# A change to a kernel

A Trainium2 kernel in raw Bass. Each change is traced through the code before it is run; then its result is given, and at the end why.

## The inputs

From the reference program:

~~~python
kernel_name = 'mk_decoder_postln_d2_seqx_r4_0ffa7b'
~~~

The reference program's inputs, by name, type and shape:

~~~text
x: float32 [4, 512, 512]
ctx_1024: float32 [4, 512, 256]
L0_attn_input_ln_w: float32 [512]
L0_attn_w_in: float32 [2048, 512]
L0_attn_conv_w: float32 [1024, 1, 4]
L0_attn_conv_b: float32 [1024]
L0_attn_w_x: float32 [160, 1024]
L0_attn_dt_ln_w: float32 [128]
L0_attn_b_ln_w: float32 [16]
L0_attn_c_ln_w: float32 [16]
L0_attn_w_dt: float32 [1024, 128]
L0_attn_b_dt: float32 [1024]
L0_attn_A_log: float32 [1024, 16]
L0_attn_D_skip: float32 [1024]
L0_attn_w_out: float32 [512, 1024]
L0_attn_pre_ff_ln_w: float32 [512]
L0_attn_w_gate: float32 [1408, 512]
L0_attn_w_up: float32 [1408, 512]
L0_attn_w_down: float32 [512, 1408]
L0_xattn_in_proj_w: float32 [512, 256]
L0_xattn_conv_w: float32 [512, 4]
L0_xattn_conv_b: float32 [512]
L0_xattn_x_proj_w: float32 [48, 512]
L0_xattn_dt_proj_w: float32 [512, 16]
L0_xattn_dt_proj_b: float32 [512]
L0_xattn_A_log: float32 [512, 16]
L0_xattn_D: float32 [512]
L0_ffn_gate_weight: float32 [8, 512]
L0_ffn_w_gate: float32 [8, 352, 512]
L0_ffn_w_up: float32 [8, 352, 512]
L0_ffn_w_down: float32 [8, 512, 352]
L0_ffn_sw_gate: float32 [704, 512]
L0_ffn_sw_up: float32 [704, 512]
L0_ffn_sw_down: float32 [512, 704]
L1_attn_w_norm: float32 [512]
L1_attn_w_qkv: float32 [512, 6144]
L1_attn_w_out: float32 [2048, 512]
L1_attn_pm: float32 [2, 32, 16, 64]
L1_xattn_Wq: float32 [128, 256]
L1_xattn_bq: float32 [128]
L1_xattn_Wk: float32 [128, 256]
L1_xattn_bk: float32 [128]
L1_ffn_router_weight: float32 [64, 512]
L1_ffn_router_bias: float32 [64]
L1_ffn_expert_bias: float32 [64, 512]
~~~

## The kernel

This version passes the check below. Parts that the changes do not touch are left out, as marked.

~~~python
import concourse.bass as bass
from concourse import mybir
from contextlib import ExitStack
P = 128
SEQS, TOK, HID = 4, 512, 512
KC = HID // P
TT = TOK // P
DI, NST, RANK, TAPS = 1024, 16, 128, 4
UC = DI // P
CTX, DIB, RANKB = 256, 512, 16
CC = CTX // P
ROWSB = 64
FF = 1408
FA = FF // P
EXP, FE, FS = 8, 352, 704
SHARED = -(-FS // P)
ROUTED = EXP * FE // P
FC = SHARED + ROUTED
TOPK = 2
NBLK = (TOPK * TOK + EXP * (P - 1)) // P
FB = [(i, min(P, FE - i)) for i in range(0, FE, P)]
HIDMAX = FA
HEADS, DH, SEG = 32, 64, 4
FOLDS = HEADS * DH // P
EXR = 64
NSLOT, SLOT = 5, 1024
NHB = 3
BC = 2 * NST
HOP, SLACK, LOAD = 0.15, 0.4, 4.5
EPS, EPS_LN = 1e-6, 1e-5
EPS_SEG = 1.1920929e-07
NEG = -3.0e38
_PACK = [("in_ln", KC), ("pre_ln", KC), ("conv_bA", UC), ("conv_wA", UC * TAPS), ("dt_bA", UC),
# ... lines 34 to 38 left out
COL = {}
PACK = 0
# ... lines 41 to 43 left out
UNITS = 3 * SEQS
PER = {"c_mm": 4, "c_up": 4, "c_conv": 4, "c_u": 4, "c_th": 4, "c_tr": 1, "c_tn": 1, "c_bc": 2,
# ... lines 46 to 49 left out
       "v": 4, "lv": 7, "vpart": 4, "down": 20, "gt": FA + SHARED, "gu": FA + SHARED, "th": FA + SHARED, "sg": FA + SHARED,
       "hid": FA + SHARED, "bx": NBLK, "xe_b": NBLK, "bg": 4 * NBLK, "bth": NBLK, "bsg": NBLK, "bhid": NBLK, "bt": NBLK, "te_b": NBLK,
       "bd": 2 * NBLK, "ye_b": NBLK, "msk": 1, "rank": 1, "pos": 1, "eid": 1, "scat": 16 * TOPK * TT, "gath0": 16 * TT, "gath1": 16 * TT,
       "cy": TT, "cz": TT, "nat": 5, "gz": TT, "g1": TT, "g2": TT, "route": 2, "rt": 21, "ft": 9, "rexp": 1,
       "qk": 2, "qk_sb": 2, "en": TT, "en_max": TT, "en_exp": TT, "en_t": TT, "att": TT,
       "en_rec": TT, "en_sc": TT, "score": 1, "sg_s": 5, "sg_p": 1, "seg_exp": 1, "att_t": 1, "att_sb": 1, "fexp": 1, "wm": 2,
       "wt_t": 1, "wt": 1, "xs": TT, "bn": 2, "y": TT, "res_t": 1}
def banks(b):
    return 4 if b else 2
def span(t, k):
    return (0, FA) if t == "ffn_down" else (0, SHARED)
def plan():
    nodes = {}
    def put(rank, task, engine, us, *after):
        nodes[task, engine] = (rank, us, [a if len(a) == 3 else a + (0,) for a in after if a])
    def chain(rank, task, parts, *after):
        for engine, us in parts:
            put(rank, task, engine, us, *after)
            after = ((task, engine),)
        return after[0]
# ... lines 70 to 101 left out
    for b in range(SEQS):
# ... lines 103 to 109 left out
        chain(60, ("c_bc", b, 0), [("pe", 3.6), ("dve", 2.1)], (("c_th", b, 3), "dve"),
              (("sb", NST * (3 * b - 2) - 1, 0), "dve") if b else None)
        put(20, ("hx_load", b, 0), "act", 0.1, (("p_mm", b - 1, 2 * UC - 1), "pe") if b else None)
        for k in range(KC):
            chain(20, ("p_sq", b, k), [("act", 0.6), ("pe", 0.9)], (("hx_load", b, 0), "act", 6),
                  (("p_sq", b, k - 2), "pe") if k >= 2 else None, (("c_bc", min(b, 1), 0), "dve"),
                  (("p_th", b - 1, UC - 1), "dve") if b else None, (("p_bs", b - 1, 0), "dve") if b else None)
        at = chain(20, ("p_nrm", b, 0), [("act", 2.7), ("dve", 2.9)], (("p_sq", b, KC - 1), "pe"))
        for n in range(UC):
            put(20, ("p_mm", b, n), "pe", 3.6, at, (("p_ev", b, n - banks(b)), "dve") if n >= banks(b) else None,
                (("p_mm", b, n - 1), "pe") if n else None, (("folded", 0, 0), "dve") if b == 1 else None,
                (("p_gz", b - 1, 2 * UC - 4 + n), "dve") if b > 1 and n < 4 else None)
            chain(20, ("p_ev", b, n), [("act", 0.75), ("dve", 2.6)], (("p_mm", b, n), "pe"),
                  (("p_ev", b, n - 1), "act") if n else None,
                  (("p_bb", b - 1, 1), "pe") if b > 1 else None, (("u_out", b - 1, n // 4), "act", 9) if b > 1 else None)
            chain(20, ("p_th", b, n), [("act", 0.6), ("dve", 0.7)], (("p_ev", b, n), "dve"))
            if b and n % 4 == 3:
                put(20, ("u_out", b, n // 4), "act", 0.1, (("p_th", b, n), "dve"))
        put(20, ("p_bc", b, 0), "pe", 3.6, (("p_th", b, UC - 1), "dve"))
        at = chain(20, ("p_bc", b, 1), [("pe", 3.6), ("act", 0.6)], (("p_bc", b, 0), "pe"))
        at = chain(20, ("p_bt", b, 0), [("pe", 0.9), ("act", 2.7), ("dve", 0.75)], at)
        put(20, ("p_bb", b, 0), "pe", 3.6, at)
# ... lines 132 to 135 left out
        for n in range(UC, 2 * UC):
            free = ("p_gz", b, n - banks(b)) if n >= UC + banks(b) else ("p_ev", b, n - banks(b)) if b else ("p_bs", b, 0)
            put(35, ("p_mm", b, n), "pe", 3.6, (free, "dve"), (("p_mm", b, n - 1), "pe"))
            chain(35, ("p_gz", b, n), [("act", 0.6), ("dve", 0.7)], (("p_mm", b, n), "pe"),
                  (("z_out", b - 1, (n - UC) // 4), "act", 9) if b > 1 else None,
                  (("p_gz", b, n - 1), "act") if n > UC else None)
# ... lines 142 to 149 left out
    for k in range(FOLDS):
        put(70, ("fold", 0, k), "pe", 2.8, (("p_gz", 0, 2 * UC - 1), "dve"), (("fold", 0, k - 1), "pe") if k else None)
    put(70, ("folded", 0, 0), "dve", 1.5, (("fold", 0, FOLDS - 1), "pe"))
    for b in range(SEQS):
        at = (("xmix", b - 1, TT - 1), "pe") if b else (("folded", 0, 0), "dve")
# ... lines 155 to 169 left out
        def hidden(kind, chunks, at, us):
            for c in chunks:
                wait = []
                if c - 2 >= chunks[0]:
                    wait.append(((kind + "_ev", b, c - 2), "dve"))
                if kind == "ffn" and b and c < 2:
                    wait.append((("bias_d", b - 1, 0), "dve"))
                put(30, (kind + "_mm", b, c), "pe", 3.6, at, *wait)
                put(30, (kind + "_mu", b, c), "pe", 3.6, ((kind + "_mm", b, c), "pe"))
                at = ((kind + "_mu", b, c), "pe")
                chain(30, (kind + "_ev", b, c), [("act", 0.6), ("dve", us)], ((kind + "_mm", b, c), "pe"),
                      (("c_bc", 1, 0), "dve") if kind == "ffn" and b == c == 0 else None,
                      (("bias_y", b - 1, 0), "dve", 4) if kind == "ffn" and b and c < 2 else None)
                nodes[(kind + "_ev", b, c), "dve"][2].append(at + (0,))
        def blocks(at):
            for j in range(NBLK):
                def first(n, lag=0):
                    put(30, ("bx", b, n), "pe", 1.5, (("bt", b, n - 2), "act") if n >= 2 else (("exp_ev", b, SHARED - 2 + n), "dve"),
                        (("scat", b, 0), "pool", 4.5) if n < 2 else None)
                    put(30, ("bx", b, n), "act", 0.65, (("bx", b, n), "pe"), (("bg", b, 4 * n - 5), "pe") if n >= 2 else None)
                def gates(n, ks):
                    for k in ks:
                        put(30, ("bg", b, 4 * n + k), "pe", 1.35, (("bg", b, 4 * n + k - 1), "pe") if k else (("bx", b, n), "act"),
                            (("bd", b, 2 * n - 3), "act") if n >= 2 and k == 0 else None)
                    if 3 in ks:
                        chain(30, ("bh", b, n), [("act", 0.55), ("dve", 1.1)], (("bg", b, 4 * n + 3), "pe"),
                              (("bt", b, n - 2), "pe") if n >= 2 else None)
                if j == 0:
                    first(0)
                    first(1)
                    gates(0, range(4))
                if j + 1 < NBLK:
                    gates(j + 1, (0, 1))
                put(30, ("bt", b, j), "pe", 1.2, (("bh", b, j), "dve"))
                put(30, ("bt", b, j), "act", 0.55, (("bt", b, j), "pe"), (("bd", b, 2 * j - 3), "pe") if j >= 2 else None)
                if j + 1 < NBLK:
                    gates(j + 1, (2, 3))
                if j + 2 < NBLK:
                    first(j + 2)
                put(30, ("bd", b, 2 * j), "pe", 1.85, (("bt", b, j), "act"))
                put(30, ("bd", b, 2 * j + 1), "pe", 0.95, (("bd", b, 2 * j), "pe"))
                put(30, ("bd", b, 2 * j + 1), "act", 0.75, (("bd", b, 2 * j + 1), "pe"))
            put(30, ("gath", b, 0), "pool", 8, (("bd", b, 2 * NBLK - 1), "act", 4))
            return ("bd", b, 2 * NBLK - 1), "act"
        def downs(kind, lo, hi, *after):
            for k in range(lo, hi):
                put(30, (kind + "_down", b, k), "pe", 3.6, ((kind + "_ev", b, hi - 1), "dve"),
                    ((kind + "_down", b, k - 1), "pe") if k > lo else None, *after)
            put(30, (kind + "_down", b, k), "dve", 2.9, ((kind + "_down", b, k), "pe"))
            return (kind + "_down", b, k), "dve"
        def norm(n, at, us):
            chain(30, ("ln", b, n), [("dve", us + 0.3), ("act", 5.6)], at)
            if n:
                chain(30, ("ln_t", b, n), [("pe", 3.6), ("act", 2.4)], (("ln", b, n), "act", -0.6))
            return ("ln_t" if n else "ln", b, n), "act"
# ... lines 225 to 265 left out
def lender(task):
    t, b, n = task
    if t in ("p_mm", "mix") and n % 2 == 0:
        return t, b, n + 1
    if t in ("p_bc", "p_bb") and n == 0:
        return t, b, 1
    if t == "att_qk" and n == 0:
# ... lines 273 to 277 left out
    if t in ("ffn_down", "exp_down") and (n - span(t, n)[0]) % 2 == 0:
        return t, b, min(n + 1, span(t, n)[1] - 1)
    return task if t in ("c_bc", "fold", "bg", "bd") else None
def schedule():
    nodes = plan()
    spot = {k: i for i, k in enumerate(nodes)}
    left = {k: len(v[2]) for k, v in nodes.items()}
    users = {}
    for k, (_, _, after) in nodes.items():
        for t, e, _ in after:
            users.setdefault((t, e), []).append(k)
    ready = {"pe": [], "act": [], "dve": [], "pool": []}
    for k in nodes:
        if not left[k]:
            ready[k[1]].append((0.0, k))
    free = dict.fromkeys(ready, 0.0)
    end, lent = {}, []
    order = {e: [] for e in ready}
    def start(x):
        at, (task, engine) = x
        if engine == "pe" and lender(task) and len(lent) >= NSLOT:
            at = max(at, end.get((lent[-NSLOT], "pe"), 1e9) + LOAD)
        return max(at, free[engine])
    while any(ready.values()):
        best = {e: min(start(x) for x in r) for e, r in ready.items() if r}
        engine = min(best, key=lambda e: best[e])
        limit = best[engine] + SLACK
        pick = min((x for x in ready[engine] if start(x) <= limit), key=lambda x: (nodes[x[1]][0], spot[x[1]]))
        begin, k = start(pick), pick[1]
        ready[engine].remove(pick)
        if engine == "pe" and lender(k[0]):
            lent.append(lender(k[0]))
        end[k] = free[engine] = begin + nodes[k][1]
        order[engine].append(k[0])
        for u in users.get(k, ()):
            left[u] -= 1
            if not left[u]:
                ready[u[1]].append((max(end[t, e] + lag + HOP for t, e, lag in nodes[u][2]), u))
    return order
SIGNALS = (
# ... lines 318 to 321 left out
    ["h_stat", "h_mm", "h_tr", "h_tstat", "h_bstat", "h_dtm", "b_row", "c_row",
     "h_sq", "h_ln", "h_rstd", "h_up", "h_th", "h_bsq", "dt_abs", "dt_exp", "dt_log", "da",
     "h_xn", "h_tap", "h_conv", "h_u", "h_gz", "h_tn", "h_bcf", "h_bc", "dt_one", "dt_sum", "dt_res", "delta",
     "dbu", "scan", "hc", "skip", "h_done", "firsts", "acc"] +
    ["mm", "gt", "gu", "fold", "folded", "down", "stat", "nat", "res_t", "route", "bx", "bg", "bt", "bd", "rank", "qk", "en", "en_t", "score",
     "att_t", "wt_t",
     "sq", "ln", "rstd", "th", "rexp", "qk_sb", "en_exp", "seg_exp", "att_sb", "fexp", "xs",
     "x1", "xn", "sg", "hid", "xe_b", "bth", "bsg", "bhid", "te_b", "ye_b", "msk", "pos", "eid", "scat", "gath0", "gath1", "cy", "cz",
     "count", "relay", "xb0", "xb1", "yst0", "yst1", "v", "lv", "vpart", "xe", "bst", "shift", "nrm", "gz", "g1", "g2", "rt", "en_max",
     "en_rec", "en_sc", "sg_s", "sg_p", "ft", "wm", "wt", "bn", "y", "resid", "att"])
def build(nc, pack, w_in, w_x, w_bc, w_dt, x_in_w, x_proj_w, x_dt_w, w_out, w_fgu, w_fdn, w_egu, w_edn,
          w_qk, ebias, w_qo, pm, xT, ctxT, out):
    f32, f32r, u32 = mybir.dt.float32, mybir.dt.float32r, mybir.dt.uint32
    ALU, ACT, AX = mybir.AluOpType, mybir.ActivationFunctionType, mybir.AxisListType
    with ExitStack() as ctx:
        def sb(name, shape, dt=f32):
            return ctx.enter_context(nc.sbuf_tensor(name, shape, dt))
        s = {n: ctx.enter_context(nc.semaphore(n)) for n in SIGNALS}
        every = range(min(x.num for x in s.values()), max(x.num for x in s.values()) + 1)
        ps = ctx.enter_context(nc.psum_tensor("ps", [P, 8, 512], f32))
        pk = sb("pk", [P, PACK])
# ... lines 343 to 363 left out
        X = sb("X", [P, KC, TOK])
        V = sb("V", [P, KC, TOK])
        T1 = sb("T1", [P, KC, TOK])
        T2 = sb("T2", [P, KC, TOK])
        R = sb("R", [P, TOK])
        hid = sb("hid", [P, HIDMAX, TOK])
        sm = sb("sm", [P, 76])
        egu = nc.dram_tensor("egu", [EXP, KC, P, 2 * FE], f32).ap()
        xrows = nc.dram_tensor("xrows", [NBLK * P, HID], f32).ap()
        yrows = nc.dram_tensor("yrows", [NBLK * P, HID], f32).ap()
        su = nc.dram_tensor("su", [SEQS, 2, P, 4 * TOK], f32).ap()
        sz = nc.dram_tensor("sz", [SEQS, 2, P, 4 * TOK], f32).ap()
        st = nc.dram_tensor("st", [SEQS, P, TOK], f32).ap()
        sr = nc.dram_tensor("sr", [SEQS, 2 * BC, TOK], f32).ap()
        edn = w_edn.rearrange("c p m -> (c p) m")
        def c(name, i=0, n=1, parts=P):
            return pk[0:parts, COL[name] + i:COL[name] + i + n]
        def dav(i):
            return da[:, i, :].rearrange("p (c t) -> p c t", t=TOK)
        def hbv(i):
            return hb[:, i, :].rearrange("p (c t) -> p c t", t=TOK)
# ... lines 385 to 395 left out
        S = hid[:, 8, :]
        aT = hid[:, 9, :]
        th = T1[:, 0:2, :]
        def ucb(b):
            return hid[:, 0:UC, :] if b else ucv
        def zb(b, g):
            return yg[:, g, :] if b == 0 else X[:, g, :] if g < 4 else T2[:, g - 4, :]
        def tnb(b):
            return T1[:, 0, :] if b else tn[:, :]
        def bcfb(b):
            return R[0:BC, :] if b else bcf[:, :]
        def bcrb(b):
            return T1[0:2 * BC, 1, :].bitcast(f32r) if b else bcr
        def bank(b, n):
            return n % 4 if b else 4 + 2 * (n % 2)
        def yb(b):
            return yb2[:, b % 2]
        def cx(b):
            return hid[:, 0:CC, :] if b < 2 else V[:, 0:CC, :]
        def htc(b):
            return hid[:, 2:4, :] if b < 2 else V[:, 2:4, :]
        at = {"sm": 0, "hid": 0}
        def small(n, home="sm"):
            at[home] += n
            return (sm if home == "sm" else hid[:, 10, :])[:, at[home] - n:at[home]]
        def small3(e, home="sm"):
            return small(TT * e, home).rearrange("p (t e) -> p t e", e=e)
        rm, rw = small3(EXP), small3(2, "hid")
        rs, r4, nmax, esum, shift = (small(TT) for _ in range(5))
        rq = rs
        re, rp, rf, rc = (small3(EXP, "hid") for _ in range(4))
        masks = small(TOPK * TT * EXP, "hid").rearrange("p (k t e) -> p k t e", t=TT, e=EXP)
        ri = small3(EXP, "hid").bitcast(u32)
        smx = small(P, "hid")
        picked = small(TOPK * TT * EXP, "hid")
        nblk, ends, starts, pos = (small(EXP, "hid") for _ in range(4))
        posu = small(EXP, "hid").bitcast(u32)
        eid, eidu, eoff = small(NBLK, "hid"), small(NBLK, "hid").bitcast(u32), small(NBLK, "hid").bitcast(u32)
        fl = hid[:, 6, 0:TT * EXR].rearrange("p (t e) -> p t e", e=EXR)
        fr = hid[:, 6, TT * EXR:2 * TT * EXR].rearrange("p (t e) -> p t e", e=EXR)
        fw = hid[:, 7, 0:TT * EXR].rearrange("p (t e) -> p t e", e=EXR)
        wT = hid[0:EXR, 10, :]
        bn = small3(6)
        mv = sb("mv", [P, TT, 2])
        Aneg = c("A_logA", 0, 12 * NST).rearrange("p (c n) -> p c n", n=NST)
        def wide(ap, n):
            return ap.unsqueeze(1).to_broadcast([ap.shape[0], n, ap.shape[-1]])
        BDk = R[:, 0:128].rearrange("p (c j) -> p c j", j=8)
        BDn = R[:, 128:256].rearrange("p (c j) -> p c j", j=8)
        BDv = T2[:, :, :].rearrange("p a t -> p (a t)").rearrange("p (c m) -> p c m", m=P)
        def of(name, b, v):
            return s[name], PER[name] * b + v
        order = schedule()
        def pieces(e):
            r, end, f, out = SHARED * P + e * FE, SHARED * P + (e + 1) * FE, 0, []
            while r < end:
                cc, m = divmod(r, P)
                w = min(P - m, end - r)
                out.append((cc, m, f, w))
                r, f = r + w, f + w
            return out
        def xb(j):
            return hid[:, 6 + j % 2, :]
        def xt(j):
            return hid[:, 8 + j % 2, :]
        def hb_(j):
            return T1[:, j % 2, 0:FE]
        def ht_(j):
            return X[:, 2 + j % 2, 0:3 * P]
        def yo(j):
            return X[:, j % 2, :]
        def loads():
            fold, n = 0, []
            downs = {}
            for t, b, i in order["pe"]:
                if t == "p_mm" and i % 2 == 0:
                    n.append((w_in[i // 2],) + of("h_mm", b, i + 2))
                elif t == "p_bc" and i == 0:
                    n.append((w_x,) + of("h_tr", b, 1))
                elif t == "p_bb" and i == 0:
                    n.append((w_bc,) + of("h_tr", b, 2))
                elif t == "dt_mm" and i == 0:
                    a = b % 3 - 1
                    n.append((w_dt[:, 512 * a:512 * a + 512] if a >= 0 else x_dt_w, s["h_dtm"], 4 * b + 4))
                    if b == 2:
                        n += [("relay", e, 0) for e in range(EXP)]
                elif t == "c_mm" and i == 0:
                    n.append((x_in_w,) + of("c_mm", b, 4))
                elif t == "c_bc":
                    n.append((x_proj_w,) + of("c_tr", b, 1))
                elif t == "fold":
                    n.append((w_qo[i], s["folded"], i + 1))
                elif t == "mix" and i % 2 == 0:
                    n.append((w_out[i // 2],) + of("mm", b, i // 2 + 1))
                elif t == "ffn_mm":
                    n.append((w_fgu[i],) + of("gu", b, i + 1))
                elif t == "exp_mm":
                    n.append((w_egu[i],) + of("gu", b, FA + i + 1))
                elif t == "bg":
                    j, k = divmod(i, 4)
                    if i == 0:
                        n += [("rows", b, 0), ("rows", b, 1)]
                    if k == 0:
                        n.append(("pick", b, j))
                    elif k == 3 and j + 2 < NBLK:
                        n.append(("rows", b, j + 2))
                    n.append(((k, j),) + of("bg", b, i + 1))
                elif t == "bd":
                    n.append(((4 + i % 2, i // 2),) + of("bd", b, i + 1))
                elif t in ("ffn_down", "exp_down") and (i - span(t, i)[0]) % 2 == 0:
                    lo, hi = span(t, i)
                    w = w_fdn if t == "ffn_down" else w_edn
                    m = min(2, hi - i)
                    src = w[i:i + m].rearrange("c p m -> p c m")
                    if i + m < hi:
                        fold += 1
                        n.append((src, s["fold"], fold))
                    else:
                        n.append((src,) + of("down", b, 4 if t == "ffn_down" else 8))
                elif t == "att_qk" and i == 0:
                    n.append((w_qk,) + of("qk", b, 2))
                elif t == "out":
                    n.append(b)
            return n
        with nc.Block(no_gpsimd_drain=True) as block:
            @block.sync
            def _(sp):
                sp.dma_start(pk[:, :], pack).then_inc(s["pk_in"], 16)
                used, picked_e, picked_r = [], {}, {}
                for item in loads():
                    if isinstance(item, int):
                        for t in range(TT):
                            sp.wait_ge(*of("y", item, t + 1))
                            sp.dma_start(out[item, t * P:(t + 1) * P, :], ynat[:, t, :]).then_inc(s["out_done"], 16)
                        continue
                    if item[0] == "relay":
                        e = item[1]
                        if e == 0:
                            sp.dma_start(eb[:, :], ebias).then_inc(s["eb_in"], 16)
                            sp.dma_start(xrows, edn[0:NBLK * P, :]).then_inc(s["relay"], 16)
                        for cc, m, f, w in pieces(e):
                            for g in range(2):
                                sp.dma_start(egu[e, :, :, g * FE + f:g * FE + f + w].rearrange("k p m -> p k m"),
                                             w_egu[cc].rearrange("p (g k m) -> p g k m", k=KC, m=P)[:, g, :, m:m + w])\
                                    .then_inc(s["relay"], 16)
                        continue
                    if item[0] == "rows":
                        _, b, j = item
                        if j < 2:
                            sp.wait_ge(*of("scat", b, 16 * TOPK * TT))
                        if j >= 2:
                            sp.wait_ge(*of("bx", b, j - 1))
                        elif b:
                            sp.wait_ge(*of("bx", b - 1, NBLK))
                        sp.dma_start(hid[:, 6 + j % 2, :], xrows[j * P:(j + 1) * P, :]).then_inc(s[f"xb{j % 2}"], 16)
                        continue
                    if item[0] == "pick":
                        _, b, j = item
                        if j == 0:
                            sp.wait_ge(*of("eid", b, 1))
                            if b == 0:
                                sp.wait_ge(s["relay"], 16 * (1 + 2 * sum(len(pieces(e)) for e in range(EXP))))
                        picked_e[j % 2] = sp.value_load(eidu[0:1, j:j + 1], min_val=0, max_val=EXP - 1)
                        picked_r[j % 2] = sp.value_load(eoff[0:1, j:j + 1], min_val=0, max_val=(EXP - 1) * FE)
                        continue
                    src, free, value = item
                    if isinstance(src, tuple):
                        part, j = src
                        if part < 4:
                            src = egu[bass.ds(picked_e[j % 2], 1), part, :, :].rearrange("o p m -> p (o m)")
                        else:
                            rows = edn[SHARED * P:, :] if part == 4 else edn[SHARED * P + 2 * P:, :]
                            src = rows[bass.ds(picked_r[j % 2], 2 * P if part == 4 else FE - 2 * P), :]
                            if part == 4:
                                src = src.rearrange("(a p) m -> p a m", p=P)
                    k = len(used)
                    if k >= NSLOT:
                        sp.wait_ge(*used[k - NSLOT])
                    used.append((free, value))
                    shape = src.shape
                    if len(shape) == 3:
                        dst = ring[:, k % NSLOT, 0:shape[1] * shape[2]].rearrange("p (a m) -> p a m", m=shape[2])
                    else:
                        dst = ring[0:shape[0], k % NSLOT, 0:shape[1]]
                    sp.dma_start(dst, src).then_inc(s[f"slot{k % NSLOT}"], 16)
                sp.wait_ge(s["out_done"], 16 * TT * SEQS)
            @block.tensor
            def _(pe):
                used = [0]
                def slot():
                    k = used[0]
                    used[0] += 1
                    pe.wait_ge(s[f"slot{k % NSLOT}"], 16 * (k // NSLOT + 1))
                    return ring[:, k % NSLOT, :]
                cur = {}
                def down(b, k, lo, hi, done):
                    if (k - lo) % 2 == 0:
                        cur["down"] = slot()
                    base = (k - lo) % 2 * HID
                    pe.wait_ge(*of("hid", b, done + hi - lo))
                    for e in range(TT):
                        i = pe.matmul(ps[:, e, :], hid[:, k - lo, e * P:(e + 1) * P], cur["down"][:, base:base + HID],
                                      start=(k == lo), stop=(k == hi - 1 and done > 0))
                        if k == hi - 1:
                            i.then_inc(s["down"], 1)
                    if (k - lo) % 2 == 1 and k < hi - 1:
                        i.then_inc(s["fold"], 1)
                def brow(n):
                    u, m = divmod(n, NST)
                    se, bc = (selr, bcr) if u % 3 else (selx, bcx)
                    pe.matmul(ps[:, 5, :], se[:, m:m + 1].to_broadcast([2 * BC, P]), bc, start=True, stop=True)\
                        .then_inc(s["b_row"], 1)
                for t, b, n in order["pe"]:
                    if t == "p_sq":
                        if n == 0:
                            pe.wait_ge(*of("c_bc", min(b, 1), 2))
                            if b:
                                pe.wait_ge(*of("h_rstd", b - 1, 3))
                        pe.wait_ge(*of("h_sq", b, n + 1))
                        pe.matmul(ps[:, 6, :], ones, ht[:, n % 2, :], start=(n == 0), stop=(n == KC - 1))\
                            .then_inc(s["h_stat"], 1)
                    elif t == "p_mm":
                        if n % 2 == 0:
                            cur["w"] = slot()
# ... lines 620 to 641 left out
                        i.then_inc(s["h_mm"], 1)
                    elif t == "p_bc":
                        if n == 0:
                            cur["x"] = slot()
# ... lines 646 to 717 left out
                    elif t == "sa":
# ... lines 719 to 724 left out
                        pe.matmul(ps[:, 7, :], se[:, NST + m:NST + m + 1].to_broadcast([2 * BC, P]), bc,
                                  start=True, stop=True).then_inc(s["c_row"], 1)
                    elif t == "fold":
                        w = slot()
                        if n == 0:
# ... lines 730 to 787 left out
                    elif t == "bx":
                        pe.wait_ge(s[f"xb{n % 2}"], 16 * (b * ((NBLK + 1 - n % 2) // 2) + n // 2 + 1))
                        if n < 2:
                            pe.wait_ge(*of("hid", b, FA + SHARED - 1 + n))
# ... lines 792 to 796 left out
                    elif t == "bg":
                        j, k = divmod(n, 4)
                        w = slot()
                        if k == 0:
                            pe.wait_ge(*of("xe_b", b, j + 1))
                        pe.matmul(ps[:, 2 * (j % 2), 0:FE], xt(j)[:, k * P:(k + 1) * P], w[:, 0:FE],
                                  start=(k == 0), stop=(k == KC - 1))
                        if k == 0 and j >= 2:
                            pe.wait_ge(*of("ye_b", b, j - 1))
                        pe.matmul(ps[:, 2 * (j % 2) + 1, 0:FE], xt(j)[:, k * P:(k + 1) * P], w[:, FE:2 * FE],
                                  start=(k == 0), stop=(k == KC - 1)).then_inc(s["bg"], 1)
                    elif t == "bt":
# ... lines 809 to 812 left out
                    elif t == "bd":
# ... lines 814 to 817 left out
                        for i, (f, rows) in enumerate(FB):
                            if i // 2 == half:
                                o = i % 2 * HID
                                x = pe.matmul(ps[:, 2 * (j % 2) + 1, :], ht_(j)[0:rows, f:f + P], w[0:rows, o:o + HID],
                                              start=(i == 0), stop=(i == len(FB) - 1))
                        x.then_inc(s["bd"], 1)
                    elif t == "ffn_down":
                        down(b, n, 0, FA, 0)
                    elif t == "exp_down":
                        if n == 0:
                            pe.wait_ge(*of("ye_b", b, NBLK))
                        down(b, n, 0, SHARED, FA)
                    elif t == "res_t":
# ... lines 831 to 934 left out
            def _(act):
                cnt = {"ln": 0, "h_ln": 0}
                def rstd(dst, src, key, eps, parts=P, scale=1.0):
                    pre = "h_" if key == "h" else ""
                    n = cnt[pre + "ln"] = cnt[pre + "ln"] + 1
                    act.preload_act_table_set("natural_log_exp_and_others")
                    act.activation(dst, src, ACT.Ln, bias=c("eps", eps, 1, parts), scale=scale).then_inc(s[pre + "ln"], 1)
                    act.wait_ge(s[pre + "ln"], n)
                    act.activation(dst, dst, ACT.Exp, scale=-0.5).then_inc(s[pre + "rstd"], 1)
                def exps(n):
                    u, m = divmod(n, NST)
                    for k in range(4):
                        i = act.activation(dav(n % 2)[:, k, 1:], dl[:, k, 1:], ACT.Exp,
                                           scale=Aneg[:, (4 * (u % 3 - 1) if u % 3 else UC) + k, m:m + 1])
                    i.then_inc(s["da"], 1)
# ... lines 950 to 962 left out
                for t, b, n in order["act"]:
# ... lines 964 to 1055 left out
                    elif t == "t_load1":
# ... lines 1057 to 1060 left out
                        act.dma_start(bcr.bitcast(f32), sr[b]).then_inc(s["t_in"], 16)
                    elif t == "p_bc" and n:
                        act.wait_ge(*of("h_tr", b, 1))
                        if b > 1:
# ... lines 1065 to 1159 left out
                    elif t == "bh":
                        act.wait_ge(*of("bg", b, 4 * n + 4))
                        if n >= 2:
                            act.wait_ge(*of("bt", b, n - 1))
                        act.activation(hb_(n), ps[:, 2 * (n % 2), 0:FE], ACT.Tanh, scale=0.5).then_inc(s["bth"], 1)
                    elif t == "bt":
                        act.wait_ge(*of("bt", b, n + 1))
# ... lines 1167 to 1169 left out
                    elif t == "bd":
                        j = n // 2
                        act.wait_ge(*of("bd", b, n + 1))
                        done = b * ((NBLK + 1 - j % 2) // 2) + j // 2
                        if done:
                            act.wait_ge(s[f"yst{j % 2}"], 16 * done)
# ... lines 1176 to 1242 left out
            def _(dve):
                def spread(b, n, src):
                    for e in range(TT):
                        i = dve.bn_stats(bn[:, e, :], src[:, e, :])
                    i.then_inc(s["bst"], 1)
                    dve.wait_ge(*of("bst", b, 3 * n + 1))
                    for e in range(TT):
                        i = dve.bn_aggr(mv[:, e, :], bn[:, e, :])
                    i.then_inc(s["bst"], 1)
                    dve.wait_ge(*of("bst", b, 3 * n + 2))
                    dve.tensor_scalar(mv[:, :, 0], mv[:, :, 0], -1.0, None, ALU.mult).then_inc(s["bst"], 1)
                def grow(b, base):
                    for e in range(TT):
                        dve.wait_ge(*of("down", b, base + e + 1))
                        dve.tensor_tensor(nat[:, e, :], ps[:, e, :], nat[:, e, :], ALU.add).then_inc(s["vpart"], 1)
# ... lines 1258 to 1261 left out
                def stage(name, i):
                    steps[name] += 1
                    i.then_inc(s[name], 1)
                    dve.wait_ge(s[name], steps[name])
                def step(i):
                    stage("rt", i)
                def fstep(i):
                    stage("ft", i)
                def conv(pre, b, n, home, dst, w):
                    dve.wait_ge(*of(pre + "_up", b, n + 1))
                    for tap in (2, 1, 0):
                        lag = 3 - tap
                        i = dve.scalar_tensor_tensor(out=dst[:, lag:], in0=ps[:, home, 0:TOK - lag],
                                                     scalar=c(w, n * TAPS + tap), in1=dst[:, lag:],
                                                     op0=ALU.mult, op1=ALU.add)
                        if tap:
                            stage("h_tap", i)
                        else:
                            i.then_inc(s[pre + "_conv"], 1)
                def silu(pre, b, n, h, u):
                    dve.wait_ge(*of(pre + "_th", b, n + 1))
                    dve.scalar_tensor_tensor(out=u, in0=h, scalar=1.0, in1=u, op0=ALU.add, op1=ALU.mult)\
                        .then_inc(s[pre + "_u"], 1)
                def dbu(n):
                    m = n % NST
                    dve.wait_ge(s["b_row"], n + 1)
                    if m >= NHB:
                        dve.wait_ge(s["acc"], n - NHB + 1)
                    dve.tensor_tensor(hbv(m % NHB), du[:, :, :], wide(ps[:, 5, :], 4), ALU.mult).then_inc(s["dbu"], 1)
# ... lines 1291 to 1310 left out
                for t, b, n in order["dve"]:
# ... lines 1312 to 1420 left out
                    elif t == "bh":
                        g = 2 * (n % 2)
                        dve.wait_ge(*of("bth", b, n + 1))
                        dve.scalar_tensor_tensor(out=hb_(n), in0=hb_(n), scalar=1.0, in1=ps[:, g, 0:FE],
                                                 op0=ALU.add, op1=ALU.mult).then_inc(s["bsg"], 1)
                        dve.wait_ge(*of("bsg", b, n + 1))
                        dve.scalar_tensor_tensor(out=hb_(n), in0=hb_(n), scalar=0.5, in1=ps[:, g + 1, 0:FE],
                                                 op0=ALU.mult, op1=ALU.mult).then_inc(s["bhid"], 1)
                    elif t == "comb":
# ... lines 1430 to 1497 left out
                    elif t == "route_c":
                        pr = ps[:, 4, 0:(TT + 1) * EXP].rearrange("p (t e) -> p t e", e=EXP)
                        many = picked.rearrange("p (e m) -> p e m", m=EXP)
                        both = picked.rearrange("p (k t e) -> p k t e", t=TT, e=EXP)
                        past = smx[:, 0:NBLK * EXP].rearrange("p (j e) -> p j e", e=EXP)
                        if b:
                            dve.wait_ge(*of("gath1", b - 1, 16 * TT))
                            dve.wait_ge(*of("bg", b - 1, 4 * NBLK))
                        dve.wait_ge(*of("rank", b, 1))
                        step(dve.tensor_tensor(many, pr[:, TT, :].unsqueeze(2).to_broadcast([P, EXP, EXP]),
# ... lines 1508 to 1517 left out
                        dve.tensor_copy(posu, pos).then_inc(s["pos"], 1)
                        step(dve.tensor_tensor(past, wide(ends, NBLK),
                                               count[:, 0:NBLK].unsqueeze(2).to_broadcast([P, NBLK, EXP]), ALU.is_le))
                        step(dve.tensor_reduce(eid, past, AX.X, ALU.add))
                        dve.tensor_scalar(eidu, eid, float(EXP - 1), None, ALU.min)
                        dve.tensor_scalar(eoff, eid, float(EXP - 1), float(FE), ALU.min, ALU.mult).then_inc(s["eid"], 1)
                    elif t == "att_row":
                        dve.wait_ge(*of("en", b, n + 1))
# ... lines 1526 to 1556 left out
                    elif t == "xmix":
                        dve.wait_ge(*of("down", b, 12 + n + 1))
                        dve.tensor_tensor(nat[:, n, :], ps[:, n, :], nat[:, n, :], ALU.add).then_inc(s["lv"], 1)
                    elif t == "bias_a":
                        pf = ps[:, 0, 0:TT * EXR].rearrange("p (t e) -> p t e", e=EXR)
                        dve.wait_ge(*of("route", b, 2))
                        fstep(dve.tensor_tensor(fl[:, :, :], pf, wide(c("rbias", 0, EXR), TT), ALU.add))
                        for e in range(TT):
                            i = dve.max(rm[:, e, :], fl[:, e, :])
                        fstep(i)
                        fstep(dve.tensor_tensor(fl[:, :, :], fl[:, :, :], rm[:, :, 0:1].to_broadcast([P, TT, EXR]), ALU.subtract))
                    elif t == "bias_b":
                        dve.wait_ge(*of("fexp", b, 1))
                        fstep(dve.tensor_reduce(rs, fl[:, :, :], AX.X, ALU.add))
                        fstep(dve.reciprocal(rs, rs))
                        fstep(dve.tensor_tensor(fl[:, :, :], fl[:, :, :], rs.unsqueeze(2).to_broadcast([P, TT, EXR]), ALU.mult))
                        for e in range(TT):
                            i = dve.max(rm[:, e, :], fl[:, e, :])
                        fstep(i)
                        for e in range(TT):
                            i = dve.match_replace(fr[:, e, :], rm[:, e, :], fl[:, e, :], 0.0)
                        fstep(i)
                        dve.tensor_tensor(fw[:, :, :], fl[:, :, :], fr[:, :, :], ALU.subtract).then_inc(s["wm"], 1)
                        fstep(dve.tensor_reduce(rs, rm[:, :, :], AX.X, ALU.add))
                        dve.tensor_scalar(rs, rs, 1.0, None, ALU.add).then_inc(s["wm"], 1)
                    elif t == "bias_c":
                        dve.wait_ge(*of("wt_t", b, 1))
                        dve.tensor_copy(wT, ps[0:EXR, 0, :]).then_inc(s["wt"], 1)
                    elif t == "bias_d":
                        for e in range(TT):
                            dve.wait_ge(*of("down", b, 16 + e + 1))
                            i = dve.tensor_tensor(T1[:, e, :], ps[:, e, :], T1[:, e, :], ALU.add)
                        i.then_inc(s["lv"], 1)
                        dve.wait_ge(*of("lv", b, 7))
                        for e in range(TT):
                            i = dve.bn_stats(bn[:, e, :], T1[:, e, :])
                        i.then_inc(s["bn"], 1)
                        dve.wait_ge(*of("bn", b, 1))
                        for e in range(TT):
                            i = dve.bn_aggr(mv[:, e, :], bn[:, e, :])
                        i.then_inc(s["bn"], 1)
                    elif t == "bias_y":
                        dve.wait_ge(*of("rstd", b, 8))
                        for e in range(TT):
                            dve.tensor_scalar(ynat[:, e, :], T1[:, e, :], mv[:, e, 0:1], r4[:, e:e + 1],
                                              ALU.subtract, ALU.mult).then_inc(s["y"], 1)
            @block.gpsimd
            def _(pool):
                pool.memset(BDk[:, :, :], 0.0).then_inc(s["memz"], 1)
                pool.memset(BDn[:, :, :], 0.0).then_inc(s["memz"], 1)
                pool.memset(BDv[:, :, :], 0.0).then_inc(s["memz"], 1)
                for t, b, n in order["pool"]:
                    if t == "t_sq":
                        pool.wait_ge(*of("x1", b, KC))
                        pool.wait_ge(*of("x_in", b, 16))
                        pool.tensor_tensor(X[:, :, :], X[:, :, :], V[:, :, :], ALU.add).then_inc(s["resid"], 1)
                    elif t == "scat":
                        pool.wait_ge(*of("pos", b, 1))
                        pool.wait_ge(*of("nrm", b, TT))
                        if b == 0:
                            pool.wait_ge(s["relay"], 16 * (1 + 2 * sum(len(pieces(e)) for e in range(EXP))))
                        else:
                            pool.wait_ge(*of("bx", b - 1, NBLK))
                        for k in range(TOPK):
                            for e in range(TT):
                                o = k * TT + e
                                pool.indirect_dma_start(xrows, bass.IndirectOffsetOnAxis(ap=posu[:, o:o + 1], axis=0),
                                                        nat[:, e, :], None).then_inc(s["scat"], 16)
                    elif t == "gath":
                        pool.wait_ge(*of("ye_b", b, NBLK))
                        pool.wait_ge(s["yst0"], 16 * (b + 1) * ((NBLK + 1) // 2))
                        pool.wait_ge(s["yst1"], 16 * (b + 1) * (NBLK // 2))
                        for k, name in enumerate(("gath0", "gath1")):
                            for e in range(TT):
                                o = k * TT + e
                                pool.indirect_dma_start(hid[:, 6 + e, :] if k else X[:, e, :], None, yrows,
                                                        bass.IndirectOffsetOnAxis(ap=posu[:, o:o + 1], axis=0))\
                                    .then_inc(s[name], 16)
                    elif t == "dt_b":
                        pool.wait_ge(s["dt_exp"], b + 1)
                        pool.tensor_tensor(dl[:, :, :], dl[:, :, :], hbv(1), ALU.add).then_inc(s["dt_sum"], 1)
                    elif t == "dt_c":
                        pool.wait_ge(s["dt_res"], 2 * b + 1)
                        pool.memset(da[:, :, :].rearrange("p i (c t) -> p (i c) t", t=TOK)[:, :, 0:1], 0.0)\
                            .then_inc(s["firsts"], 1)
                    elif t == "sb":
                        u, m = divmod(b, NST)
                        pool.wait_ge(s["hc"], b + 1)
                        if m < NST - 1:
                            pool.wait_ge(s["scan"], b + 2)
                        if m:
                            pool.wait_ge(s["acc"], b)
                        else:
                            pool.wait_ge(s["skip"], u + 1)
                        sums = yb(u // 3) if m == NST - 1 and u % 3 == 0 else ya[:, :, :]
                        pool.tensor_tensor(sums, ya[:, :, :], hbv(m % NHB), ALU.add).then_inc(s["acc"], 1)
        nc.all_engine_barrier(sems_to_clear=every)
def kernel(**inputs):
    import numpy as np
    import concourse.bacc as _bacc
    from concourse import mybir as _mybir
    from concourse.bass_utils import run_bass_kernel_spmd as _run
    g = {k: np.asarray(v) for k, v in inputs.items()}
    f = np.float32
    def cols(v, n):
        v = v.reshape((n, P) + v.shape[1:])
        return np.moveaxis(v, 0, 1).reshape(P, -1)
    def tiles(w, mc, kc):
        return np.ascontiguousarray(w.reshape(mc, P, kc, P).transpose(0, 3, 2, 1)).reshape(mc, P, kc * P)
    pack = np.zeros((P, PACK), f)
    def put(name, v):
        v = v.reshape(v.shape[0], -1)
        pack[:v.shape[0], COL[name]:COL[name] + v.shape[1]] = v
    A, B, M, D, E, F = "L0_attn_", "L0_xattn_", "L0_ffn_", "L1_attn_", "L1_xattn_", "L1_ffn_"
    put("in_ln", cols(g[A + "input_ln_w"], KC))
    put("pre_ln", cols(g[A + "pre_ff_ln_w"], KC))
    put("conv_bA", cols(g[A + "conv_b"], UC))
    put("conv_wA", cols(g[A + "conv_w"].reshape(DI, TAPS), UC))
    put("dt_bA", cols(g[A + "b_dt"], UC))
    put("DA", cols(g[A + "D_skip"], UC))
    put("A_logA", cols(g[A + "A_log"], UC))
# ... lines 1678 to 1691 left out
    rows = np.arange(64)
    put("group", ((rows[:, None] % 32 == np.arange(ROUTED * 4)[None] // (FE // 32)) & (rows[:, None] % 32 < EXP)).astype(f))
    put("ident", np.eye(P, dtype=f))
    put("gate", cols(np.ascontiguousarray(g[M + "gate_weight"].T), KC))
# ... lines 1696 to 1708 left out
    arrays = {
# ... lines 1710 to 1719 left out
        "w_fdn": g[A + "w_down"].T.reshape(FA, P, HID),
        "w_egu": np.concatenate([tiles(up_all[0], FC, KC), tiles(up_all[1], FC, KC)], axis=2),
        "w_edn": dn_all.reshape(FC, P, HID),
        "w_qk": np.concatenate([tiles(g[E + "Wq"], 1, CC)[0], tiles(g[E + "Wk"], 1, CC)[0]], axis=1),
# ... lines 1724 to 1732 left out
    for name, a in arrays.items():
        a = np.ascontiguousarray(a)
        feeds["in_" + name] = a
        args.append(nc.dram_tensor("in_" + name, a.shape, _mybir.dt.from_np(a.dtype), kind="ExternalInput").ap())
    args.append(nc.dram_tensor("out", (SEQS, TOK, HID), _mybir.dt.float32, kind="ExternalOutput").ap())
# ... lines 1738 to 1741 left out
~~~

## The check

Each version is built for the chip and then run in the instruction-level simulator with its race detector on. The run must end, and the outputs must be finite and agree with the reference within bounds. A version can fail by a data race, a semaphore race, a deadlock, NaN or inf, wrong values, a read of memory that it has not written, or a refusal by the build. The simulator fills memory that was never written with NaN and refuses most reads of bytes that still belong to an earlier tile.

## Change 1, to the kernel above

~~~diff
--- before.py
+++ after.py
@@ -454,6 +454,12 @@
                 out.append((cc, m, f, w))
                 r, f = r + w, f + w
             return out
+        copies = [(xrows, edn[0:NBLK * P, :])]
+        for e in range(EXP):
+            for cc, m, f, w in pieces(e):
+                for g in range(2):
+                    copies.append((egu[e, :, :, g * FE + f:g * FE + f + w].rearrange("k p m -> p k m"),
+                                   w_egu[cc].rearrange("p (g k m) -> p g k m", k=KC, m=P)[:, g, :, m:m + w]))
         def xb(j):
             return hid[:, 6 + j % 2, :]
         def xt(j):
@@ -465,20 +471,21 @@
         def yo(j):
             return X[:, j % 2, :]
         def loads():
-            fold, n = 0, []
+            fold, left, n = 0, 0, []
             downs = {}
             for t, b, i in order["pe"]:
                 if t == "p_mm" and i % 2 == 0:
                     n.append((w_in[i // 2],) + of("h_mm", b, i + 2))
-                elif t == "p_bc" and i == 0:
+                if t == "p_mm" and b and i % 2 == 0:
+                    n += [("relay", k, 0) for k in range(left, min(left + 2, len(copies)))]
+                    left = min(left + 2, len(copies))
+                if t == "p_bc" and i == 0:
                     n.append((w_x,) + of("h_tr", b, 1))
                 elif t == "p_bb" and i == 0:
                     n.append((w_bc,) + of("h_tr", b, 2))
                 elif t == "dt_mm" and i == 0:
                     a = b % 3 - 1
                     n.append((w_dt[:, 512 * a:512 * a + 512] if a >= 0 else x_dt_w, s["h_dtm"], 4 * b + 4))
-                    if b == 2:
-                        n += [("relay", e, 0) for e in range(EXP)]
                 elif t == "c_mm" and i == 0:
                     n.append((x_in_w,) + of("c_mm", b, 4))
                 elif t == "c_bc":
@@ -529,15 +536,9 @@
                             sp.dma_start(out[item, t * P:(t + 1) * P, :], ynat[:, t, :]).then_inc(s["out_done"], 16)
                         continue
                     if item[0] == "relay":
-                        e = item[1]
-                        if e == 0:
+                        if item[1] == 0:
                             sp.dma_start(eb[:, :], ebias).then_inc(s["eb_in"], 16)
-                            sp.dma_start(xrows, edn[0:NBLK * P, :]).then_inc(s["relay"], 16)
-                        for cc, m, f, w in pieces(e):
-                            for g in range(2):
-                                sp.dma_start(egu[e, :, :, g * FE + f:g * FE + f + w].rearrange("k p m -> p k m"),
-                                             w_egu[cc].rearrange("p (g k m) -> p g k m", k=KC, m=P)[:, g, :, m:m + w])\
-                                    .then_inc(s["relay"], 16)
+                        sp.dma_start(*copies[item[1]]).then_inc(s["relay"], 16)
                         continue
                     if item[0] == "rows":
                         _, b, j = item
@@ -554,7 +555,7 @@
                         if j == 0:
                             sp.wait_ge(*of("eid", b, 1))
                             if b == 0:
-                                sp.wait_ge(s["relay"], 16 * (1 + 2 * sum(len(pieces(e)) for e in range(EXP))))
+                                sp.wait_ge(s["relay"], 16 * len(copies))
                         picked_e[j % 2] = sp.value_load(eidu[0:1, j:j + 1], min_val=0, max_val=EXP - 1)
                         picked_r[j % 2] = sp.value_load(eoff[0:1, j:j + 1], min_val=0, max_val=(EXP - 1) * FE)
                         continue
@@ -1614,7 +1615,7 @@
                         pool.wait_ge(*of("pos", b, 1))
                         pool.wait_ge(*of("nrm", b, TT))
                         if b == 0:
-                            pool.wait_ge(s["relay"], 16 * (1 + 2 * sum(len(pieces(e)) for e in range(EXP))))
+                            pool.wait_ge(s["relay"], 16 * len(copies))
                         else:
                             pool.wait_ge(*of("bx", b - 1, NBLK))
                         for k in range(TOPK):
~~~

### Trace

1. Hunks in order.
   - `copies` is a new build-time list. Its first pair is `(xrows, edn[0:NBLK * P, :])`. After that come two `egu` slices per piece of each expert. It touches DRAM `xrows`, `egu` and the inputs.
   - `loads()` gains a counter `left`. At each `p_mm` with `b` nonzero and `i` even it appends up to two `("relay", k, 0)` items. The `elif t == "p_bc"` becomes `if`. The block that appended eight relay items at `dt_mm` with `b == 2` is removed.
   - The SP relay branch issues one copy per item, and also the `eb` load when `item[1] == 0`.
   - The SP wait in the `pick` branch for `b == 0` becomes `16 * len(copies)`.
   - The Pool wait in `scat` for `b == 0` becomes `16 * len(copies)`.

2. Does the new branching in `loads()` lose or double a load? `p_mm` with even `i` appends `w_in[i // 2]` in the first `if`, then the relay items. The third `if` chain tests `p_bc`, `p_bb`, `dt_mm` and so on, none of which equals `p_mm`. Other tasks skip the first two tests and enter the chain as before. The ring order seen by `slot()` on the tensor engine is therefore unchanged, because relay items `continue` before `k = len(used)`. This closes.

3. Length of `copies`. `pieces(e)` starts at `r = 768 + 352 * e`, since `SHARED = 6` and `6 * 128 = 768`.
   - e=0: offset 0 in the tile, widths 128, 128, 96, so 3 pieces.
   - e=1: offset 96, widths 32, 128, 128, 64, so 4 pieces.
   - e=2: offset 64, widths 64, 128, 128, 32, so 4 pieces.
   - e=3: offset 32, widths 96, 128, 128, so 3 pieces.
   - e=4 starts at 1408 = 11 * 128, offset 0, so the pattern repeats: 3, 4, 4, 3.

   The total is 28 pieces, two copies each, plus the `xrows` copy: 57. The old expression `1 + 2 * sum(...)` also gives 57, so both waits still ask for 16 * 57 = 912. The target is consistent with the old one.

4. Do the copy slices have matching shapes? For e=1's first piece, `cc, m = divmod(1120, 128)` is (8, 96), with w = 32 and f = 0. The destination `egu[1, :, :, g*352:g*352+32]` rearranged gives [128, 4, 32]. The source `w_egu[8]` viewed as p g k m and cut to m 96:128 gives [128, 4, 32]. These are the same expressions as in the removed code, with the loop variables evaluated eagerly when appended. Both sides are DRAM, and a plain copy on the SP queue is legal. This closes.

5. How many relay items are actually appended? The condition is `t == "p_mm" and b and i % 2 == 0`.
   - `plan()` creates `("p_mm", b, n)` for `n in range(UC)` and for `n in range(UC, 2 * UC)`, with `UC = 1024 // 128 = 8`. That makes n = 0 to 15 for each `b in range(SEQS)`, with `SEQS = 4`.
   - Eight values of n are even, and b is 1, 2 or 3, so there are 24 triggers.
   - First trigger: `left` = 0, items 0 and 1, `left` = 2. Twelfth: items 22 and 23, `left` = 24. Last, the twenty-fourth: items 46 and 47, `left` = 48.

   `len(copies)` is 57, so `min(left + 2, 57)` never clips. Items 48 to 56 are never appended.

6. Could anything else issue the missing nine copies or raise `relay`? After the main loop SP only waits on `out_done`. The old `dt_mm` block is gone. The only printed `then_inc(s["relay"], 16)` is the one in the relay branch. Keys of `nodes` are unique, so a repeated `put` would not create extra tasks. Another b or n would fall outside `w_in[i // 2]` or the four sequences. The highest total `relay` can reach is 48 * 16 = 768.

7. Who waits for 912? Pool at `scat` with b = 0: `pool.wait_ge(s["relay"], 16 * len(copies))`, so it stays at 768 of 912 at best. SP at `("rows", 0, 0)`: `sp.wait_ge(*of("scat", b, 16 * TOPK * TT))`, which is 16 * 2 * 4 = 128 increments from Pool's scatters, and these are never issued. SP stops there, ahead of its own `pick` wait for the same 912. No later ring load goes out, and the rest follows. Whether all 24 triggers precede the first `bg` in `order["pe"]` depends on the list scheduler, but any other order only lowers the count that can arrive.

8. Does the earlier issue open a hazard met before that? The `eb` load moves from `dt_mm` b=2 to the first `p_mm` of b=1. Its allocation and its readers are in left-out lines, so nothing is claimed about them. `xrows` and `egu` are separate DRAM tensors, with no printed access before the scatter or the `pick` loads, both behind the 912 wait. The fill of `xrows` is item 0, and a partial count is never accepted because the wait needs the full number. The Trainium skill's DMA page states that only the full increment means all data landed; here the full number is demanded but cannot be supplied.

9. Weighing. Step 5 is certain on every schedule: 57 copies are required and at most 48 are queued, so `relay` ends at 768 or less against 912. No printed line shows an earlier race, since every consumer of the moved copies sits behind the unreachable wait. The run is forecast to stop with Pool waiting on `relay` and SP waiting on `scat`.

Verdict before the run: it deadlocks (chance of passing: 2 in 100).

### Result

The version deadlocked.

~~~text
DeadlockException: Deadlock detected!
simulate(): machine quiescent with 16 timeline(s) still parked — deadlock:
  Core 0: PL is stuck at I-17733 (RegisterMove, just before kernel.py:1624): relay (Sem222) is 768 and must be >= 912. Everything found on this core that adds to it has run; SP I-222 (DMACopy, kernel.py:541) is the last in program order.
  Core 0: DVE is stuck at I-14656 (TensorTensor
~~~

## Trying a fix

Step 5 found this: 24 triggers times two items queue 48 of 57 copies. The message's `relay` value 768 is 16 * 48, and Pool's 912 is 16 * 57. The DVE line is cut. All copies must be queued before `("rows", 0, 0)`; three per trigger suffices.

~~~diff
--- before.py
+++ after.py
@@ -478,6 +478,6 @@
                     n.append((w_in[i // 2],) + of("h_mm", b, i + 2))
                 if t == "p_mm" and b and i % 2 == 0:
-                    n += [("relay", k, 0) for k in range(left, min(left + 2, len(copies)))]
-                    left = min(left + 2, len(copies))
+                    n += [("relay", k, 0) for k in range(left, min(left + 3, len(copies)))]
+                    left = min(left + 3, len(copies))
                 if t == "p_bc" and i == 0:
                     n.append((w_x,) + of("h_tr", b, 1))
~~~

Nineteen triggers of three queue exactly 57 copies, and `min` clips the rest. The failed run reached 768, so all 24 triggers precede the blocked `("rows", 0, 0)`; `relay` can now reach 912. Ring order and slot waits stay unchanged. The remaining risk is the earlier `eb` load: its storage and readers are left out, and a conflict after the old stopping point could still show. Chance of passing: 88 in 100.

The patched version passed the check.

The pass confirms that all 57 copies arrive, so that the waits on `relay` can pass; the patched version was not run on a chip. The patch cures the fault and keeps the spreading over the `p_mm` triggers, in groups of three instead of two. It gives up only that finer spacing. The literal 3 is still tied to the trigger count by no line: a flush of `copies[left:]` before the first `("rows", 0, 0)` would be another place to mend. The `eb` caution rested on left-out lines, and so does the word "earlier": the printed lines do not show whether the first `p_mm` of `b` 1 comes before `dt_mm` of `b` 2 in `order["pe"]`.

## Why change 1 failed

The deciding rule comes from the code and the message: a wait above the sum of all increments never passes. Before the change, one block at `dt_mm` queued every expert's pieces, and the waits took their count from the same `pieces(e)`, so the number of pieces could not differ between the two. A chip would hang as well, as the debugging page of the Trainium skill lists unsatisfiable semaphore waits as a cause; not run there.

The trace in hindsight. Steps 5 to 7 decided it, and their counts hold. One detail of step 3 is false: e=4 starts at 768 + 4 * 352 = 2176 = 17 * 128, not at 1408, which is only the distance from 768. The offset in the tile is 0 either way, so the repeat of 3, 4, 4, 3 and the total of 28 stand. The result settles the doubt in step 6 about another source of `relay`: everything found that adds to it had run. It also settles the order question at the end of step 7, since the increments of all 24 triggers arrived before the stop. The doubt in step 8 about the moved `eb` load rested on left-out lines; the patched version issues it at the same place and passed the check.

To carry over. When a block of DMAs is spread over the iterations of another loop, multiply the triggers by the items per trigger and compare the product with the length of the list that the waits use, and look for a flush of the remainder.
